# A change to a kernel

A Trainium2 kernel in raw Bass. Each change is traced through the code before it is run; then its result is given, and at the end why.

## The inputs

From the reference program:

~~~python
kernel_name = 'mk_cond_seq_d4_seqx_r8_f13a5c'
~~~

The reference program's inputs, by name, type and shape:

~~~text
x: float32 [2, 512, 144]
cond_1152: float32 [2, 144]
L0_cond_Wq: float32 [144, 144]
L0_cond_Wk: float32 [144, 144]
L0_cond_Wv: float32 [144, 144]
L0_cond_Wp: float32 [144, 144]
L0_cond_bp: float32 [144]
L0_cond_W1: float32 [144, 576]
L0_cond_b1: float32 [576]
L0_cond_W2: float32 [576, 144]
L0_cond_b2: float32 [144]
L0_cond_Wa: float32 [144, 864]
L0_cond_ba: float32 [864]
L1_cond_w_qkv: float32 [144, 432]
L1_cond_b_qkv: float32 [432]
L1_cond_w_proj: float32 [144, 144]
L1_cond_b_proj: float32 [144]
L1_cond_w_fc1: float32 [144, 576]
L1_cond_b_fc1: float32 [576]
L1_cond_w_fc2: float32 [576, 144]
L1_cond_b_fc2: float32 [144]
L1_cond_w_ada: float32 [144, 864]
L1_cond_b_ada: float32 [864]
L2_cond_W_qkv: float32 [144, 432]
L2_cond_b_qkv: float32 [432]
L2_cond_W_proj: float32 [144, 144]
L2_cond_b_proj: float32 [144]
L2_cond_W_fc1: float32 [144, 576]
L2_cond_b_fc1: float32 [576]
L2_cond_W_fc2: float32 [576, 144]
L2_cond_b_fc2: float32 [144]
L2_cond_W_ada: float32 [144, 864]
L2_cond_b_ada: float32 [864]
L3_cond_ln1_w: float32 [144]
L3_cond_ln1_b: float32 [144]
L3_cond_wq: float32 [144, 144]
L3_cond_wk: float32 [144, 144]
L3_cond_wv: float32 [144, 144]
L3_cond_wo: float32 [144, 144]
L3_cond_wo_b: float32 [144]
L3_cond_ln2_w: float32 [144]
L3_cond_ln2_b: float32 [144]
L3_cond_fc1_w: float32 [144, 576]
L3_cond_fc1_b: float32 [576]
L3_cond_fc2_w: float32 [576, 144]
L3_cond_fc2_b: float32 [144]
L3_cond_ada_w: float32 [144, 864]
L3_cond_ada_b: float32 [864]
~~~

## The kernel

This version passes the check below. Parts that the changes do not touch are left out, as marked.

~~~python
from contextlib import ExitStack
import concourse.bass as bass
from concourse import mybir
F32 = mybir.dt.float32
F32R = mybir.dt.float32r
BF16 = mybir.dt.bfloat16
ACT = mybir.ActivationFunctionType
ALU = mybir.AluOpType
AX_X = mybir.AxisListType.X
P = 128
LAYERS = 4
B, T, D = 2, 512, 144
HEADS = 16
HD = D // HEADS
HID = 4 * D
TT = T // P
QUAD = 4
GROUPS = HEADS // QUAD
DREM = D - P
REM = 3 * DREM + 2
SROWS = 3 * HD
MROW = SROWS
PADD = 32
SUM = 2 * HD
HT = -(-HID // P)
HLAST = HID - (HT - 1) * P
AT = {"copy": 1, "recip0": 2, "recip1": 2, "norm0": 3, "proj0": 4, "recip2": 3, "recip3": 4, "norm1": 5, "proj1": 6,
      "xhat": 8, "spread": 9, "w1": 10, "w20": 13, "w21": 14, "next_xhat": 16, "entry": 17, "stack": 29}
ENTRY = (1, 2, 3, 4, 8, 9, 10, 11, 6, 7)
GG0 = (6, 7, 8, 9, 11, 10, 13)
MOD, GATES = (1, 3, 5), (2, 4, 6, 8)
FIRST_LEAD = 10
SHIFT_AFTER = 1
PACE = (1, 0, 1, 0, 1, 0, 1, 1, 0, 1, 2, 2, 1, 2, 2, 1, 1, 1, 1, 1, 1, 1, 1, 1, 1, 1, 1, 1, 1, 1, 1, 1)
FIRST_PACE = (1, 1, 1, 2) + (1,) * 28
UNITS = [(l, b, g) for l in range(LAYERS) for b in range(B) for g in range(GROUPS)]
QUARTERS = TT * len(UNITS)
EPS = (1e-6, 1e-6, 1e-6, 1e-5)
MLP_FUNC = (ACT.Silu, ACT.Gelu_apprx_tanh, ACT.Gelu_apprx_tanh, ACT.Gelu)
NEG = -1e30
MODS = 4
NC = 8 + MODS * B
NR = 2 * GROUPS * P + D + HID
SCALE = HD ** -0.5
class Step:
    def __init__(self, kind, a, bj, n, l=0, b=0, half=0, side=0, gg=0, p=0, u=0, t=0, e=None, m=None):
        self.kind, self.a, self.bj, self.n = kind, a, bj, n
        self.l, self.b, self.half = l, b, half
        self.side, self.gg, self.p = side, gg, p
        self.u, self.t, self.e, self.m = u, t, e, m
def make_plan():
# ... lines 52 to 55 left out
    def add(kind, a=0, bb=0, **k):
        plan.append(Step(kind, jobs["a"], jobs["b"], made.get(kind, 0), **k))
        jobs["a"] += a
        jobs["b"] += bb
        made[kind] = made.get(kind, 0) + 1
        if kind == "split":
            side = "split_k" if k["side"] else "split_q"
            made[side] = made.get(side, 0) + 1
    def chain(l, b):
        at = {}
        def put(key, kind, **k):
            at.setdefault(AT[key], []).append((kind, k))
# ... lines 68 to 88 left out
    def entry(l, b):
        at = {0: [("spread", dict(bb=2, l=l, b=b, half=0))]}
        for i, side in enumerate((0, 1) * GROUPS):
            at.setdefault(ENTRY[i], []).append(("qk", dict(bb=1, l=l, b=b, side=side, gg=i // 2)))
            at.setdefault(ENTRY[i] + 1, []).append(("split", dict(b=b, side=side, gg=i // 2)))
        for p in range(2):
            at.setdefault(ENTRY[8 + p], []).append(("v", dict(bb=1, l=l, b=b, p=p)))
        return at
    def place(first, pieces):
        for h, steps in pieces.items():
            dense.setdefault(first + h, []).extend(steps)
    dense = {}
    add("stats", b=0)
    add("mod", l=0)
    add("stack", l=0)
    add("xhat", l=0, b=0, half=0)
    first = entry(0, 0)
    for h in sorted(first):
        if h <= ENTRY[3] + 1:
            for kind, k in first[h]:
                add(kind, **k)
        else:
            dense.setdefault(h - ENTRY[3] - 10, []).extend(first[h])
    for l in range(1, LAYERS):
        dense.setdefault(MOD[l - 1] - FIRST_LEAD, []).append(("mod", dict(l=l)))
    for l in range(LAYERS):
        dense.setdefault(GATES[l] - FIRST_LEAD, []).append(("gates", dict(a=1, l=l)))
    place(-3, {0: [("stats", dict(b=1))]})
    place(1, {0: [("xhat", dict(l=0, b=1, half=0)), ("stack", dict(l=1))]})
    place(2, entry(0, 1))
    for l in range(LAYERS):
        for b in range(B):
            own = 8 * GROUPS * (B * l + b)
            place(own + 17, {0: [("copy", dict(b=b, gg=0))], GG0[0]: [("shuffle", dict(gg=0))]})
            for p in range(TT):
                place(own + 17, {GG0[1 + p]: [("recip", dict(p=p))]})
                if p % 2:
                    place(own + 17, {GG0[5 + p // 2]: [("norm", dict(l=l, b=b, gg=0, p=p // 2))]})
            place(own + 32, chain(l, b))
    maxima = shifts = owed = 0
# ... lines 129 to 155 left out
        if e is not None and h in exps_last:
            add("exp", **exps)
    return plan
def span(l, tile):
    return P * tile if l == 0 else 0
def program(nc, A, out):
    plan = make_plan()
    ctx = ExitStack()
    with ctx:
        def sb(name, shape, dt=F32):
            return ctx.enter_context(nc.sbuf_tensor(name, shape, dt))
        def sem(name):
            return ctx.enter_context(nc.semaphore(name))
        X = sb("X", [P, B * TT, D])
        w_qk = sb("w_qk", [P, 2, 2, GROUPS, P])
        w_v = sb("w_v", [P, LAYERS, D])
        w_1 = sb("w_1", [P, 2, HID])
        raw_r = sb("raw_r", [REM, NR])
        w_r = sb("w_r", [REM, 2, NR], F32R)
        w_2 = sb("w_2", [P, LAYERS, HT, D])
        w_p = sb("w_p", [P, LAYERS, 2, D])
        cB = sb("cB", [P, B, D])
        sB = sb("sB", [P, B, D + 1])
# ... lines 179 to 182 left out
        sTb = sb("sTb", [P, B, P])
        sRb = sb("sRb", [P, B, P])
        mod = sb("mod", [P, LAYERS, MODS, B])
# ... lines 186 to 195 left out
        half = sb("half", [P, TT])
        Qs = sb("Qs", [P, B, GROUPS, T], F32R)
        Ks = sb("Ks", [P, B, GROUPS, T], F32R)
        Qz = sb("Qz", [P, 2, QUAD, T], F32R)
        Kz = sb("Kz", [P, 2, QUAD, T], F32R)
        V = sb("V", [P, B, TT, HEADS, PADD])
        probs = sb("probs", [P, 2 * QUAD, T])
        NM = MODS * (D + 1)
        flat = probs[:, :, :].rearrange("p a b -> p (a b)")
        adaT = flat[:, 0:LAYERS * NM].rearrange("p (l n) -> p l n", l=LAYERS)
        ada = flat[:, LAYERS * NM:LAYERS * (NM + 2 * D)].rearrange("p (l n) -> p l n", l=LAYERS)
        prod1 = flat[:, LAYERS * (NM + 2 * D):LAYERS * (NM + 2 * D) + NM]
        part = sb("part", [P, 2, T], F32R)
        full = sb("full", [P, 2, T])
        nmr = sb("nmr", [P, TT])
        mx = sb("mx", [P, TT, QUAD])
        mrow = sb("mrow", [P, TT, P], BF16)
        ctxS = sb("ctxS", [P, T])
        ctxN = sb("ctxN", [P, 2, T])
        flat = ctxN[:, :, :].rearrange("p a b -> p (a b)")
        adar = flat[:, 0:2 * D]
        prod0 = flat[:, 2 * D:2 * D + NM]
        sums = sb("sums", [P, T])
        tmp = sb("tmp", [P, TT, D])
        st = sb("st", [P, TT, 6])
        mv = sb("mv", [P, TT, 2])
        ve = sb("ve", [P, TT])
        rstd = sb("rstd", [P, TT])
        XE = 180
        xe = sb("xe", [P, TT, XE])
        hmain = sb("hmain", [P, T])
        yrem = sb("yrem", [REM, T])
        hrnd = sb("hrnd", [REM, T], F32R)
        hrem = sb("hrem", [REM, T], F32R)
        hid = sb("hid", [P, HT, T])
        adaT3 = hid[:, :, :].rearrange("p a b -> p (a b)")[0:3 * DREM, 0:LAYERS * NM].rearrange(
            "p (l n) -> p l n", l=LAYERS)
        ringA = ctx.enter_context(nc.psum_tensor("ringA", [P, 2, 2, T], F32))
        ringB = ctx.enter_context(nc.psum_tensor("ringB", [P, 3, T], F32))
        ctxP = ctx.enter_context(nc.psum_tensor("ctxP", [P, T], F32))
        small_in = sem("small_in")
        x_in = sem("x_in")
        w_in = [sem(f"w_in{l}") for l in range(LAYERS)]
        raw_in = sem("raw_in")
        c_in = sem("c_in")
        ada_in = [sem(f"ada_in{l}") for l in range(LAYERS)]
        gate_in = sem("gate_in")
        prod_ok = sem("prod_ok")
        prod_used = sem("prod_used")
        cleared = sem("cleared")
        consts_ok = sem("consts_ok")
        pool_ops = sem("pool_ops")
        dve_ops = sem("dve_ops")
        silu_c = sem("silu_c")
        silu_b = sem("silu_b")
        mod_ok = sem("mod_ok")
        w_rounded = sem("w_rounded")
        w_ok = sem("w_ok")
        a_ready, a_free = sem("a_ready"), sem("a_free")
        b_ready, b_free = sem("b_ready"), sem("b_free")
        qk_ok = sem("qk_ok")
        xmain_ok = sem("xmain_ok")
        nmr_ok = sem("nmr_ok")
        apart_zero = sem("apart_zero")
        qz_in = [sem(f"qz_in{i}") for i in range(2)]
        kz_in = [sem(f"kz_in{i}") for i in range(2)]
        mrow_ok = sem("mrow_ok")
        pv_done = sem("pv_done")
        ctx_free = sem("ctx_free")
        norm_ok = sem("norm_ok")
        stats_ok = sem("stats_ok")
        rstd_ok = sem("rstd_ok")
        xhat_ok = sem("xhat_ok")
        hrem_ok = sem("hrem_ok")
        x_done = sem("x_done")
        stored = sem("stored")
# ... lines 272 to 284 left out
        gates_done = max(s.a + 1 for s in plan if s.kind == "gates")
# ... lines 286 to 289 left out
        n_ada = [0] * LAYERS
        n_raw = [0]
        n_gate = [0]
# ... lines 293 to 295 left out
        def load(eng, semaphore, dst, src, counter, i=0):
            eng.dma_start(dst, src).then_inc(semaphore, 16)
            counter[i] += 16
        def load_qkr(eng, l):
            if l >= 2:
                eng.wait_ge(b_ready, qk_done[l - 2, B - 1])
            if l > 0:
                eng.wait_ge(w_ok, l)
            load(eng, raw_in, raw_r[:, :], A["w_r"][l], n_raw)
            load(eng, w_in[l], w_qk[:, l % 2, :, :, :].rearrange("p s g c -> p (s g c)"), A["w_qk"][l], n_w, l)
        def load_w1(eng, l):
            if l >= 2:
                eng.wait_ge(b_ready, w1_done[l - 2, B - 1])
            load(eng, w_in[l], w_1[:, l % 2, :], A["w_1"][l], n_w, l)
        def load_rest(eng, l):
            load(eng, w_in[l], w_v[:, l, :], A["w_v"][l], n_w, l)
            load(eng, w_in[l], w_p[:, l, :, :], A["w_p"][l], n_w, l)
            load(eng, w_in[l], w_2[:, l, :, :], A["w_2"][l], n_w, l)
        def load_ada(eng, l):
            load(eng, ada_in[l], adaT[:, l, :], A["adaT_main"][l], n_ada, l)
            load(eng, ada_in[l], adaT3[:, l, :], A["adaT_rem"][l], n_ada, l)
        @block.sync
        def _(sp):
            x_v = A["x"].rearrange("b (t p) d -> p (b t) d", p=P)
            load_ada(sp, 0)
            sp.dma_start(X[:, :, :], x_v).then_inc(x_in, 16)
            load_qkr(sp, 0)
            for l in range(1, LAYERS):
                load_ada(sp, l)
            load(sp, gate_in, ada, A["ada_main"], n_gate)
            load(sp, gate_in, adar, A["ada_rem"], n_gate)
            load_rest(sp, 0)
            load_w1(sp, 0)
            def apart(what, u):
                l, b, g = UNITS[u]
                src, dst, sems, side = (Qs, Qz, qz_in, 0) if what == "q" else (Ks, Kz, kz_in, 1)
                sp.wait_ge(qk_ok, qk_job[l, b, side, g].n + 1)
                if u < 2:
                    sp.wait_ge(apart_zero, 1)
                elif what == "q":
                    sp.wait_ge(a_ready, scores_before[4 * (u - 2) + 3])
                else:
                    sp.wait_ge(b_ready, exps_before[4 * (u - 2) + 3])
                for j in range(QUAD):
                    rows = slice(PADD * j, PADD * (j + 1))
                    sp.dma_start(dst[rows, u % 2, j, :].bitcast(F32),
                                 src[rows, b, g, :].bitcast(F32)).then_inc(sems[u % 2], 16)
            requested = projected = stacked = 0
            moved = {"q": 0, "k": 0}
            split, used = {"q": 0, "k": 0}, {"q": 0, "k": 0}
            for s in plan:
                if s.kind == "split":
                    split["qk"[s.side]] += 1
                elif s.kind == "max" and s.m % TT == TT - 1 and s.p == 1:
                    used["q"] += 1
                elif s.kind == "exp" and s.e is not None and s.e % TT == TT - 1 and s.p == 1:
                    used["k"] += 1
                for what in "qk":
                    while moved[what] < min(split[what], used[what] + 2):
                        apart(what, moved[what])
                        moved[what] += 1
                if s.kind == "stack" and s.l + 1 < LAYERS and s.l < 1:
                    load_qkr(sp, s.l + 1)
                    load_w1(sp, s.l + 1)
                    for l in range(1, LAYERS):
                        load_rest(sp, l)
                    requested = 2
                projected += s.kind == "qk" and s.b == B - 1 and s.gg == GROUPS - 1 and s.side == 1
                stacked += s.kind == "stack"
                if 2 <= requested < min(projected + 2, stacked + 1, LAYERS):
                    load_qkr(sp, requested)
                    requested += 1
                if s.kind == "w1" and s.b == B - 1 and s.p == HT - 1 and s.l + 2 < LAYERS:
                    load_w1(sp, s.l + 2)
            out_v = out.rearrange("b (t p) d -> p (b t) d", p=P)
            half_batch = TT // 2
            for i in range(2 * B):
                tiles = slice(i * half_batch, (i + 1) * half_batch)
                sp.wait_ge(x_done, i + 1)
                sp.dma_start(out_v[:, tiles, :], X[:, tiles, :]).then_inc(stored, 16)
            sp.wait_ge(stored, 2 * B * 16)
        @block.scalar
        def _(act):
# ... lines 379 to 384 left out
            load(act, small_in, modr[3 * DREM:REM, :, :, :].rearrange("p a b c -> p (a b c)"),
                 A["modones"], n_small)
            act.wait_ge(c_in, n_c[0])
            nc.scalar.activation(sB[:, :, 0:D], cB[:, :, :], ACT.Silu).then_inc(silu_c, 1)
            nc.scalar.activation(sT[:, :], cT[:, :], ACT.Silu).then_inc(silu_c, 1)
            nc.scalar.activation(sR[:, :], cR[:, :], ACT.Silu).then_inc(silu_c, 1)
            for s in plan:
                if s.kind == "exp" and s.e is not None:
# ... lines 393 to 395 left out
                    base = min(q0, T - 2 * P)
                    for i in range(2):
                        job = s.bj + i
                        j = 2 * s.p + i
                        act.wait_ge(b_ready, job + 1)
                        if s.e < 2 and j == 0:
                            act.wait_ge(a_ready, gates_done)
                            act.wait_ge(mod_ok, LAYERS)
                        if s.e >= 2:
                            act.wait_ge(pv_done, s.e - 1)
                        nc.scalar.activation(probs[:, QUAD * (s.e % 2) + j, q0:T],
                                             ringB[:, job % 3, q0 - base:T - base],
                                             ACT.Exp, scale=SCALE).then_inc(b_free, 1)
                elif s.kind == "spread":
                    v0 = 2 * s.half
                    act.wait_ge(mod_ok, s.l + 1)
                    act.wait_ge(b_ready, s.bj + 1)
                    if s.n >= 1:
                        act.wait_ge(hrem_ok, s.n)
                    for to in (yrem, hrnd):
                        last = nc.scalar.activation(to[:, :], ringB[0:REM, s.bj % 3, :], ACT.Identity,
# ... lines 417 to 420 left out
                    nc.scalar.activation(hmain[:, :], ringB[:, (s.bj + 1) % 3, :], ACT.Identity,
                                         scale=mod[:, s.l, v0 + 1, s.b:s.b + 1],
                                         bias=mod[:, s.l, v0, s.b:s.b + 1]).then_inc(b_free, 1)
                elif s.kind == "stack":
                    act.wait_ge(raw_in, 16 * (s.l + 1))
                    if s.l >= 2:
                        act.wait_ge(b_ready, w1_done[s.l - 2, B - 1])
                    nc.scalar.activation(w_r[:, s.l % 2, :], raw_r[:, :], ACT.Copy).then_inc(w_rounded, 1)
                elif s.kind == "qk":
                    act.wait_ge(b_ready, s.bj + 1)
                    if s.n >= 2:
                        act.wait_ge(qk_ok, s.n - 1)
                    nc.scalar.activation(part[:, s.n % 2, :], ringB[:, s.bj % 3, :], ACT.Copy)
                    nc.scalar.activation(full[:, s.n % 2, :], ringB[:, s.bj % 3, :], ACT.Copy).then_inc(b_free, 1)
                elif s.kind == "xhat":
                    act.wait_ge(nmr_ok, s.n + 1)
                    if s.n >= 1:
                        act.wait_ge(b_ready, ln_steps[s.n - 1].bj + 2)
                    for tt in range(TT):
                        last = nc.scalar.activation(xe[:, tt, 0:P], X[:, s.b * TT + tt, 0:P], ACT.Identity,
                                                    scale=rstd[:, tt:tt + 1], bias=nmr[:, tt:tt + 1])
                    last.then_inc(xmain_ok, 1)
                elif s.kind == "v":
                    act.wait_ge(b_ready, s.bj + 1)
                    if s.n == 0:
                        act.wait_ge(cleared, 1)
                    for k in range(2):
                        tt = 2 * s.p + k
# ... lines 449 to 453 left out
                                last = nc.scalar.activation(V[:, s.b, tt, h0:h0 + QUAD, HD * sx:HD * sx + HD],
                                                            src[:, sx], ACT.Copy)
                    last.then_inc(b_free, 1)
                elif s.kind == "w1":
                    rows = P if s.p < HT - 1 else HLAST
                    act.wait_ge(b_ready, s.bj + 1)
                    nc.scalar.activation(hid[0:rows, s.p, :], ringB[0:rows, s.bj % 3, :],
                                         MLP_FUNC[s.l]).then_inc(b_free, 1)
        @block.gpsimd
        def _(pool):
            done = [0]
            def then(ins):
                done[0] += 1
                return ins.then_inc(pool_ops, 1)
            def settled():
                pool.wait_ge(pool_ops, done[0])
            then(nc.gpsimd.memset(half[:, :], -0.5))
            then(nc.gpsimd.memset(sB[:, :, D:D + 1], 1.0))
            then(nc.gpsimd.memset(xe[:, :, D + 2 * DREM:XE], 0.0))
            for m in (ident, identb, maskS, maskT):
                then(nc.gpsimd.memset(m[:, :], 0.0))
            settled()
            for m in (ident, identb):
                then(nc.gpsimd.affine_select(out=m[:, :], in_=m[:, :], compare_op=ALU.not_equal, fill=1.0,
                                             base=0, pattern=[[-1, P]], channel_multiplier=1))
            then(nc.gpsimd.affine_select(out=maskS[:, :], in_=maskS[:, :], compare_op=ALU.is_ge, fill=NEG,
                                         base=0, pattern=[[-1, P]], channel_multiplier=1))
            then(nc.gpsimd.affine_select(out=maskT[:, :], in_=maskT[:, :], compare_op=ALU.is_ge, fill=NEG,
                                         base=0, pattern=[[1, P]], channel_multiplier=-1))
            settled()
            nc.gpsimd.memset(hid[HLAST:HLAST + 1, HT - 1, :], 1.0).then_inc(consts_ok, 1)
            pool.wait_ge(consts_ok, 1)
            def products(l):
                pool.wait_ge(ada_in[l], n_ada[l])
                for b in range(B):
                    if l:
                        pool.wait_ge(prod_used, B * (l - 1) + b + 1)
                    s_b = sB[:, b, :].rearrange("p (a k) -> p a k", a=1).broadcast_to([P, MODS, D + 1])
                    nc.gpsimd.tensor_tensor((prod0, prod1)[b].rearrange("p (v k) -> p v k", v=MODS),
                                            adaT[:, l, :].rearrange("p (v k) -> p v k", v=MODS), s_b,
                                            ALU.mult).then_inc(prod_ok, 1)
            def power(s):
                pool.wait_ge(stats_ok, s.n + 1)
                if s.n >= 1:
                    pool.wait_ge(xhat_ok, s.n)
                    pool.wait_ge(xmain_ok, s.n)
                nc.gpsimd.tensor_tensor(rstd[:, :], ve[:, :], half[:, :], ALU.pow).then_inc(rstd_ok, 1)
            pool.wait_ge(silu_c, 3)
            products(0)
            power(plan_xhat[0])
            then(nc.gpsimd.memset(V[:, :, :, :, HD:PADD], 0.0))
            then(nc.gpsimd.memset(V[:, :, :, :, 0:HD], 0.0))
            settled()
            for b in range(B):
                for sx in range(2):
                    v = V[:, b, :, :, SUM + sx:SUM + sx + 1].rearrange("p t (g s j) c -> p s (t g) (j c)", g=2, s=2)
                    then(nc.gpsimd.memset(v[:, sx], 1.0))
            settled()
            nc.gpsimd.memset(mrow[:, :, :], 0.0).then_inc(cleared, 1)
            then(nc.gpsimd.memset(Qz[:, :, :, :].bitcast(F32), 0.0))
            nc.gpsimd.memset(Kz[:, :, :, :].bitcast(F32), 0.0).then_inc(apart_zero, 1)
            for s in plan:
                if s.kind == "xhat" and s.n >= 1:
                    power(s)
                elif s.kind == "mod" and s.l >= 1:
                    products(s.l)
        @block.vector
        def _(dve):
            done = [0]
            def then(ins):
                done[0] += 1
                return ins.then_inc(dve_ops, 1)
            def settled():
                dve.wait_ge(dve_ops, done[0])
            dve.wait_ge(silu_c, 3)
            dve.wait_ge(consts_ok, 1)
            dve.wait_ge(small_in, n_small[0])
            then(nc.vector.tensor_scalar(sR[:, :], sR[:, :], consts[:, 4:5], consts[:, 5:6], ALU.mult, ALU.add))
# ... lines 532 to 535 left out
            def modulation(s):
                dve.wait_ge(ada_in[s.l], n_ada[s.l])
                for b in range(B):
                    for i, buf in enumerate((ctxS, sums)):
                        n = 2 * (D + 1)
                        s_b = sB[0:3 * DREM, b, :].rearrange("p (a k) -> p a k", a=1).broadcast_to(
                            [3 * DREM, 2, D + 1])
                        then(nc.vector.tensor_tensor(
                            buf[0:3 * DREM, 0:n].rearrange("p (v k) -> p v k", v=2),
                            adaT3[:, s.l, i * n:(i + 1) * n].rearrange("p (v k) -> p v k", v=2), s_b, ALU.mult))
                        shares[i] = done[0]
                    for i, buf in enumerate((ctxS, sums)):
                        dve.wait_ge(dve_ops, shares[i])
                        then(nc.vector.tensor_reduce(
                            modr[0:3 * DREM, s.l, 2 * i:2 * i + 2, b],
                            buf[0:3 * DREM, 0:n].rearrange("p (v k) -> p v k", v=2), AX_X, ALU.add))
                    dve.wait_ge(prod_ok, B * s.l + b + 1)
                    nc.vector.tensor_reduce(
                        mod[:, s.l, :, b], (prod0, prod1)[b].rearrange("p (v k) -> p v k", v=MODS),
                        AX_X, ALU.add).then_inc(prod_used, 1)
                    settled()
                dve.wait_ge(prod_used, B * (s.l + 1))
                plus = consts[:, 8:8 + MODS * B]
                for rows, dst in ((P, mod), (3 * DREM, modr)):
                    cols = dst[0:rows, s.l, :, :].rearrange("p v b -> p (v b)")
# ... lines 561 to 572 left out
            def statistics(b, tiles):
                for tt in tiles:
                    then(nc.vector.bn_stats(st[:, tt, :], X[:, b * TT + tt, :]))
            def aggregate(tiles):
                for tt in tiles:
                    then(nc.vector.bn_aggr(mv[:, tt, :], st[:, tt, :]))
            def variances(l):
                nc.vector.tensor_scalar(ve[:, :], mv[:, :, 1], EPS[l], None, ALU.add).then_inc(stats_ok, 1)
# ... lines 581 to 596 left out
            def residual(s, h):
# ... lines 598 to 619 left out
                if s.p == 1:
                    dve.wait_ge(dve_ops, first)
                    aggregate((0, 1))
                    dve.wait_ge(dve_ops, added[0])
                    statistics(s.b, tiles)
                    settled()
                    aggregate(tiles)
                    settled()
                    variances(s.l + h)
            shares = [0, 0]
            added = [0]
            shuffled = [0]
            inverted = [0]
            copies = 0
            norms = 0
            for s in plan:
                if s.kind == "stats":
                    dve.wait_ge(x_in, 16)
                    if s.n > 0:
                        dve.wait_ge(xhat_ok, s.n)
# ... lines 640 to 685 left out
                elif s.kind == "spread":
                    dve.wait_ge(b_free, s.bj + 1)
                    nc.vector.scalar_tensor_tensor(out=hrem[:, :], in0=hrnd[:, :].bitcast(F32),
                                                   scalar=consts[0:REM, 2:3], in1=yrem[:, :],
                                                   op0=ALU.mult, op1=ALU.add).then_inc(hrem_ok, 1)
                elif s.kind == "split":
                    dve.wait_ge(b_free, qk_steps[s.n].bj + 1)
                    dst = (Ks if s.side else Qs)[:, s.b, s.gg, :]
                    nc.vector.scalar_tensor_tensor(out=dst, in0=part[:, s.n % 2, :].bitcast(F32),
                                                   scalar=consts[:, s.side:s.side + 1],
                                                   in1=full[:, s.n % 2, :], op0=ALU.mult,
                                                   op1=ALU.add).then_inc(qk_ok, 1)
                elif s.kind == "copy":
                    dve.wait_ge(pv_done, 8 * (copies + 1))
                    if norms:
                        dve.wait_ge(norm_ok, norms)
                    nc.vector.tensor_copy(ctxS[:, :], ctxP[:, :]).then_inc(ctx_free, 1)
                    copies += 1
                elif s.kind == "shuffle":
                    dve.wait_ge(ctx_free, copies)
                    mask = [SUM + 1 if HD <= i < 2 * HD or i == SUM + 1 else SUM for i in range(PADD)]
                    then(nc.vector.stream_shuffle(sums[:, :], ctxS[:, :], mask))
                    shuffled[0] = done[0]
                elif s.kind == "recip":
                    cols = slice(s.p * P, (s.p + 1) * P)
                    dve.wait_ge(dve_ops, shuffled[0])
                    then(nc.vector.reciprocal(sums[:, cols], sums[:, cols]))
                    inverted[0] = done[0]
                elif s.kind == "norm":
                    cols = slice(s.p * 2 * P, (s.p + 1) * 2 * P)
                    dve.wait_ge(dve_ops, inverted[0])
                    nc.vector.tensor_tensor(ctxN[:, s.gg, cols], ctxS[:, cols], sums[:, cols],
                                            ALU.mult).then_inc(norm_ok, 1)
                    norms += 1
                elif s.kind == "proj":
# ... lines 721 to 724 left out
        def _(pe):
            def mm(out_, lhsT, rhs, start, stop):
                return nc.tensor.matmul(out_, lhsT, rhs, start=start, stop=stop)
            def claim_a(job):
                if job >= 2:
                    pe.wait_ge(a_free, job - 1)
            def claim_b(job):
                if job >= 3:
                    pe.wait_ge(b_free, job - 2)
            C_V = 2 * GROUPS * P
            C_1 = C_V + D
            def weights(s):
                pe.wait_ge(w_ok, s.l + 1)
                pe.wait_ge(w_in[s.l], n_w[s.l])
            pe.wait_ge(silu_b, 1)
            pe.wait_ge(silu_c, 3)
            for s in plan:
                if s.kind == "gates":
                    claim_a(s.a)
                    pe.wait_ge(gate_in, n_gate[0])
                    rows = slice(PADD * s.l, PADD * s.l + DREM + 1)
                    for h in range(2):
                        for b in range(B):
                            k, at = divmod(h * B + b, 3)
                            o = ringA[:, s.a % 2, k, at * D:(at + 1) * D]
                            mm(o, sTb[:, b, :], ada[:, s.l, h * D:(h + 1) * D], True, False)
                            last = mm(o, sRb[rows, b, :], adar[rows, h * D:(h + 1) * D], False, True)
                    last.then_inc(a_ready, 1)
                elif s.kind == "shift":
                    claim_a(s.a)
                    pe.wait_ge(mrow_ok, s.u + 1)
                    for qt in range(TT):
                        last = mm(ringA[:, s.a % 2, 0, qt * P:(qt + 1) * P], mrow[:, qt, :], identb[:, :], True, True)
                    last.then_inc(a_ready, 1)
                elif s.kind == "exp":
                    def score_t(i):
# ... lines 761 to 854 left out
                elif s.kind == "w1":
                    ln = ln_job[s.l, s.b, 1]
                    weights(s)
                    pe.wait_ge(b_free, ln.bj + 2)
                    pe.wait_ge(hrem_ok, ln.n + 1)
                    m = s.p
                    rows = P if m < HT - 1 else HLAST
                    claim_b(s.bj)
                    o = ringB[0:rows, s.bj % 3, :]
                    mm(o, w_1[:, s.l % 2, m * P:m * P + rows], hmain[:, :], True, False)
                    last = mm(o, w_r[:, s.l % 2, C_1 + m * P:C_1 + m * P + rows], hrem[:, :], False, True)
                    last.then_inc(b_ready, 1)
                elif s.kind == "w2":
                    claim_a(s.a)
                    pe.wait_ge(b_free, w1_done[s.l, s.b])
                    for i in range(2):
                        tt = 2 * s.p + i
                        o = ringA[:, s.a % 2, 0, i * D:(i + 1) * D]
                        for k in range(HT):
                            rows = P if k < HT - 1 else HLAST + 1
                            last = mm(o, hid[0:rows, k, tt * P:(tt + 1) * P], w_2[0:rows, s.l, k, :],
                                      k == 0, k == HT - 1)
                    last.then_inc(a_ready, 1)
def kernel(**inputs):
    import numpy as np
    import concourse.bacc as bacc
    from concourse.bass_utils import run_bass_kernel_spmd as run
    I = {name: np.asarray(a) for name, a in inputs.items()}
# ... lines 883 to 894 left out
    def stack(w):
        s = np.zeros((w.shape[0], HEADS, PADD), w.dtype)
        s[:, :, 0:SROWS] = np.tile(w.reshape(-1, HEADS, HD), (1, 1, 3))
        return s.reshape(-1, HEADS * PADD)
    w_qk = np.stack([np.concatenate([stack(a[0:P, 0:D]), stack(a[0:P, D:2 * D])], 1) for a in qkv])
# ... lines 900 to 907 left out
    w_v = np.stack([a[0:P, 2 * D:] for a in qkv])
    w_1 = np.stack([w[0:P] for w in w1])
    w_2 = np.zeros((LAYERS, P, HT, D), np.float32)
    w_p = np.zeros((LAYERS, P, 2, D), np.float32)
    both = [np.concatenate([a, v[None]], 0).reshape(D + 1, 6, D) for a, v in zip(wa, ba)]
    adaT = np.stack([a[:, [0, 1, 3, 4]].transpose(2, 1, 0).reshape(D, MODS * (D + 1)) for a in both])
    gates = np.stack([a[:, [2, 5]].reshape(D + 1, 2 * D) for a in both], 1)
    ada_rem = np.zeros((P, 2 * D), np.float32)
    c_rem = np.zeros((P, B), np.float32)
    for l in range(LAYERS):
        for k in range(HT):
            rows = w2[l][k * P:(k + 1) * P]
            w_2[l, 0:rows.shape[0], k] = rows
        w_2[l, HLAST, HT - 1] = b2[l]
        for h in range(HEADS):
            g, j = divmod(h, QUAD)
            at = PADD * j + HD * (g % 2)
            w_p[l, at:at + HD, g // 2] = wp[l][h * HD:(h + 1) * HD]
        w_p[l, SUM, 0] = bp[l]
        ada_rem[PADD * l:PADD * l + DREM + 1] = gates[P:, l]
        c_rem[PADD * l:PADD * l + DREM] = I["cond_1152"].T[P:D]
    ln = np.stack([I["L3_cond_ln1_b"], I["L3_cond_ln1_w"], I["L3_cond_ln2_b"], I["L3_cond_ln2_w"]], 1)
    ln_rem = np.concatenate([ln[P:D]] * 3 + [np.zeros((2, 4), np.float32)], 0)
    consts = np.zeros((P, NC), np.float32)
    for j in range(QUAD):
        consts[PADD * j + 2 * HD:PADD * j + 3 * HD, 0] = -1.0
# ... lines 934 to 941 left out
    modones = np.zeros((2, LAYERS, MODS, B), np.float32)
    modones[:, :, 0::2, :] = 1.0
    nc = bacc.Bacc("TRN2", target_bir_lowering=False, num_devices=1)
    arrays, args = {}, {}
    for name, a in {"x": I["x"], "c_main": I["cond_1152"].T[0:P], "c_rem": c_rem, "ln_main": ln[0:P],
                    "ln_rem": ln_rem, "w_qk": w_qk, "w_r": w_r, "w_v": w_v, "w_1": w_1, "w_2": w_2, "w_p": w_p,
                    "ada_main": gates[0:P], "ada_rem": ada_rem, "adaT_main": adaT[:, 0:P],
                    "adaT_rem": np.concatenate([adaT[:, P:]] * 3, 1), "c": I["cond_1152"], "consts": consts,
                    "modones": modones.reshape(2, LAYERS * MODS * B)}.items():
        a = np.ascontiguousarray(a)
        arrays[f"in_{name}"] = a
        args[name] = nc.dram_tensor(f"in_{name}", a.shape, mybir.dt.from_np(a.dtype), kind="ExternalInput").ap()
    out = nc.dram_tensor("out_x", (B, T, D), F32, kind="ExternalOutput").ap()
# ... lines 955 to 957 left out
~~~

## The check

Each version is built for the chip and then run in the instruction-level simulator with its race detector on. The run must end, and the outputs must be finite and agree with the reference within bounds. A version can fail by a data race, a semaphore race, a deadlock, NaN or inf, wrong values, a read of memory that it has not written, or a refusal by the build. The simulator fills memory that was never written with NaN and refuses most reads of bytes that still belong to an earlier tile.

## Change 1, to the kernel above

~~~diff
--- before.py
+++ after.py
@@ -27,8 +27,8 @@
 AT = {"copy": 1, "recip0": 2, "recip1": 2, "norm0": 3, "proj0": 4, "recip2": 3, "recip3": 4, "norm1": 5, "proj1": 6,
       "xhat": 8, "spread": 9, "w1": 10, "w20": 13, "w21": 14, "next_xhat": 16, "entry": 17, "stack": 29}
 ENTRY = (1, 2, 3, 4, 8, 9, 10, 11, 6, 7)
-GG0 = (6, 7, 8, 9, 11, 10, 13)
-MOD, GATES = (1, 3, 5), (2, 4, 6, 8)
+GG0 = (0, 7, 8, 9, 11, 10, 13)
+MOD, GATES, STACK1 = (6, 10, 14), (8, 12, 16, 20), 30
 FIRST_LEAD = 10
 SHIFT_AFTER = 1
 PACE = (1, 0, 1, 0, 1, 0, 1, 1, 0, 1, 2, 2, 1, 2, 2, 1, 1, 1, 1, 1, 1, 1, 1, 1, 1, 1, 1, 1, 1, 1, 1, 1)
@@ -100,8 +100,8 @@
     dense = {}
     add("stats", b=0)
     add("mod", l=0)
+    add("xhat", l=0, b=0, half=0)
     add("stack", l=0)
-    add("xhat", l=0, b=0, half=0)
     first = entry(0, 0)
     for h in sorted(first):
         if h <= ENTRY[3] + 1:
@@ -110,16 +110,18 @@
         else:
             dense.setdefault(h - ENTRY[3] - 10, []).extend(first[h])
     for l in range(1, LAYERS):
-        dense.setdefault(MOD[l - 1] - FIRST_LEAD, []).append(("mod", dict(l=l)))
+        dense.setdefault(MOD[l - 1], []).append(("mod", dict(l=l)))
     for l in range(LAYERS):
-        dense.setdefault(GATES[l] - FIRST_LEAD, []).append(("gates", dict(a=1, l=l)))
+        dense.setdefault(GATES[l], []).append(("gates", dict(a=1, l=l)))
     place(-3, {0: [("stats", dict(b=1))]})
-    place(1, {0: [("xhat", dict(l=0, b=1, half=0)), ("stack", dict(l=1))]})
+    place(1, {0: [("xhat", dict(l=0, b=1, half=0))]})
+    place(STACK1, {0: [("stack", dict(l=1))]})
     place(2, entry(0, 1))
     for l in range(LAYERS):
         for b in range(B):
             own = 8 * GROUPS * (B * l + b)
-            place(own + 17, {0: [("copy", dict(b=b, gg=0))], GG0[0]: [("shuffle", dict(gg=0))]})
+            place(own + 17, {0: [("copy", dict(b=b, gg=0))]})
+            place(own + 17, {GG0[0]: [("shuffle", dict(gg=0))]})
             for p in range(TT):
                 place(own + 17, {GG0[1 + p]: [("recip", dict(p=p))]})
                 if p % 2:
@@ -201,10 +203,8 @@
         V = sb("V", [P, B, TT, HEADS, PADD])
         probs = sb("probs", [P, 2 * QUAD, T])
         NM = MODS * (D + 1)
-        flat = probs[:, :, :].rearrange("p a b -> p (a b)")
-        adaT = flat[:, 0:LAYERS * NM].rearrange("p (l n) -> p l n", l=LAYERS)
-        ada = flat[:, LAYERS * NM:LAYERS * (NM + 2 * D)].rearrange("p (l n) -> p l n", l=LAYERS)
-        prod1 = flat[:, LAYERS * (NM + 2 * D):LAYERS * (NM + 2 * D) + NM]
+        tmp_flat = sb("tmp", [P, NM])
+        tmp = tmp_flat[:, 0:TT * D].rearrange("p (t d) -> p t d", d=D)
         part = sb("part", [P, 2, T], F32R)
         full = sb("full", [P, 2, T])
         nmr = sb("nmr", [P, TT])
@@ -214,9 +214,8 @@
         ctxN = sb("ctxN", [P, 2, T])
         flat = ctxN[:, :, :].rearrange("p a b -> p (a b)")
         adar = flat[:, 0:2 * D]
-        prod0 = flat[:, 2 * D:2 * D + NM]
+        prods = (flat[:, 2 * D:2 * D + NM], tmp_flat[:, :])
         sums = sb("sums", [P, T])
-        tmp = sb("tmp", [P, TT, D])
         st = sb("st", [P, TT, 6])
         mv = sb("mv", [P, TT, 2])
         ve = sb("ve", [P, TT])
@@ -228,8 +227,11 @@
         hrnd = sb("hrnd", [REM, T], F32R)
         hrem = sb("hrem", [REM, T], F32R)
         hid = sb("hid", [P, HT, T])
-        adaT3 = hid[:, :, :].rearrange("p a b -> p (a b)")[0:3 * DREM, 0:LAYERS * NM].rearrange(
-            "p (l n) -> p l n", l=LAYERS)
+        adaT = hid[:, :, :].rearrange("p a b -> p (a b)")[:, 0:LAYERS * NM].rearrange("p (l n) -> p l n", l=LAYERS)
+        adaT3 = [(probs[:, :, :] if l == 0 else w_2[:, l, :, :]).rearrange("p a b -> p (a b)")[0:3 * DREM, 0:NM]
+                 for l in range(LAYERS)]
+        gates_w = [w_1[:, 1, 0:2 * D]] + [
+            w_qk[:, 1, :, :, :].rearrange("p a b c -> p (a b c)")[:, i * 2 * D:(i + 1) * 2 * D] for i in range(3)]
         ringA = ctx.enter_context(nc.psum_tensor("ringA", [P, 2, 2, T], F32))
         ringB = ctx.enter_context(nc.psum_tensor("ringB", [P, 3, T], F32))
         ctxP = ctx.enter_context(nc.psum_tensor("ctxP", [P, T], F32))
@@ -241,6 +243,7 @@
         ada_in = [sem(f"ada_in{l}") for l in range(LAYERS)]
         gate_in = sem("gate_in")
         prod_ok = sem("prod_ok")
+        ones_ok = sem("ones_ok")
         prod_used = sem("prod_used")
         cleared = sem("cleared")
         consts_ok = sem("consts_ok")
@@ -262,6 +265,7 @@
         mrow_ok = sem("mrow_ok")
         pv_done = sem("pv_done")
         ctx_free = sem("ctx_free")
+        sums_ok = sem("sums_ok")
         norm_ok = sem("norm_ok")
         stats_ok = sem("stats_ok")
         rstd_ok = sem("rstd_ok")
@@ -313,7 +317,7 @@
             load(eng, w_in[l], w_2[:, l, :, :], A["w_2"][l], n_w, l)
         def load_ada(eng, l):
             load(eng, ada_in[l], adaT[:, l, :], A["adaT_main"][l], n_ada, l)
-            load(eng, ada_in[l], adaT3[:, l, :], A["adaT_rem"][l], n_ada, l)
+            load(eng, ada_in[l], adaT3[l], A["adaT_rem"][l], n_ada, l)
         @block.sync
         def _(sp):
             x_v = A["x"].rearrange("b (t p) d -> p (b t) d", p=P)
@@ -322,7 +326,8 @@
             load_qkr(sp, 0)
             for l in range(1, LAYERS):
                 load_ada(sp, l)
-            load(sp, gate_in, ada, A["ada_main"], n_gate)
+            for l in range(LAYERS):
+                load(sp, gate_in, gates_w[l], A["ada_main"][l], n_gate)
             load(sp, gate_in, adar, A["ada_rem"], n_gate)
             load_rest(sp, 0)
             load_w1(sp, 0)
@@ -354,12 +359,14 @@
                     while moved[what] < min(split[what], used[what] + 2):
                         apart(what, moved[what])
                         moved[what] += 1
-                if s.kind == "stack" and s.l + 1 < LAYERS and s.l < 1:
-                    load_qkr(sp, s.l + 1)
-                    load_w1(sp, s.l + 1)
+                if s.kind == "gates" and s.l == LAYERS - 1:
+                    sp.wait_ge(a_ready, gates_done)
+                    load_qkr(sp, 1)
+                    load_w1(sp, 1)
+                    requested = 2
                     for l in range(1, LAYERS):
+                        sp.wait_ge(mod_ok, l + 1)
                         load_rest(sp, l)
-                    requested = 2
                 projected += s.kind == "qk" and s.b == B - 1 and s.gg == GROUPS - 1 and s.side == 1
                 stacked += s.kind == "stack"
                 if 2 <= requested < min(projected + 2, stacked + 1, LAYERS):
@@ -399,8 +406,7 @@
                         j = 2 * s.p + i
                         act.wait_ge(b_ready, job + 1)
                         if s.e < 2 and j == 0:
-                            act.wait_ge(a_ready, gates_done)
-                            act.wait_ge(mod_ok, LAYERS)
+                            act.wait_ge(mod_ok, 1)
                         if s.e >= 2:
                             act.wait_ge(pv_done, s.e - 1)
                         nc.scalar.activation(probs[:, QUAD * (s.e % 2) + j, q0:T],
@@ -432,6 +438,13 @@
                         act.wait_ge(qk_ok, s.n - 1)
                     nc.scalar.activation(part[:, s.n % 2, :], ringB[:, s.bj % 3, :], ACT.Copy)
                     nc.scalar.activation(full[:, s.n % 2, :], ringB[:, s.bj % 3, :], ACT.Copy).then_inc(b_free, 1)
+                elif s.kind == "copy":
+                    act.wait_ge(pv_done, 8 * (s.n + 1))
+                    if s.n:
+                        act.wait_ge(norm_ok, 2 * s.n)
+                    if s.n == 0:
+                        act.wait_ge(mod_ok, LAYERS)
+                    nc.scalar.activation(ctxS[:, :], ctxP[:, :], ACT.Copy).then_inc(ctx_free, 1)
                 elif s.kind == "xhat":
                     act.wait_ge(nmr_ok, s.n + 1)
                     if s.n >= 1:
@@ -457,6 +470,8 @@
                 elif s.kind == "w1":
                     rows = P if s.p < HT - 1 else HLAST
                     act.wait_ge(b_ready, s.bj + 1)
+                    if s.n == 0:
+                        act.wait_ge(ones_ok, 1)
                     nc.scalar.activation(hid[0:rows, s.p, :], ringB[0:rows, s.bj % 3, :],
                                          MLP_FUNC[s.l]).then_inc(b_free, 1)
         @block.gpsimd
@@ -468,7 +483,6 @@
             def settled():
                 pool.wait_ge(pool_ops, done[0])
             then(nc.gpsimd.memset(half[:, :], -0.5))
-            then(nc.gpsimd.memset(sB[:, :, D:D + 1], 1.0))
             then(nc.gpsimd.memset(xe[:, :, D + 2 * DREM:XE], 0.0))
             for m in (ident, identb, maskS, maskT):
                 then(nc.gpsimd.memset(m[:, :], 0.0))
@@ -481,7 +495,7 @@
             then(nc.gpsimd.affine_select(out=maskT[:, :], in_=maskT[:, :], compare_op=ALU.is_ge, fill=NEG,
                                          base=0, pattern=[[1, P]], channel_multiplier=-1))
             settled()
-            nc.gpsimd.memset(hid[HLAST:HLAST + 1, HT - 1, :], 1.0).then_inc(consts_ok, 1)
+            nc.gpsimd.memset(sB[:, :, D:D + 1], 1.0).then_inc(consts_ok, 1)
             pool.wait_ge(consts_ok, 1)
             def products(l):
                 pool.wait_ge(ada_in[l], n_ada[l])
@@ -489,7 +503,7 @@
                     if l:
                         pool.wait_ge(prod_used, B * (l - 1) + b + 1)
                     s_b = sB[:, b, :].rearrange("p (a k) -> p a k", a=1).broadcast_to([P, MODS, D + 1])
-                    nc.gpsimd.tensor_tensor((prod0, prod1)[b].rearrange("p (v k) -> p v k", v=MODS),
+                    nc.gpsimd.tensor_tensor(prods[b].rearrange("p (v k) -> p v k", v=MODS),
                                             adaT[:, l, :].rearrange("p (v k) -> p v k", v=MODS), s_b,
                                             ALU.mult).then_inc(prod_ok, 1)
             def power(s):
@@ -517,6 +531,10 @@
                     power(s)
                 elif s.kind == "mod" and s.l >= 1:
                     products(s.l)
+                    if s.l == LAYERS - 1:
+                        pool.wait_ge(prod_ok, B * LAYERS)
+                        nc.gpsimd.memset(hid[HLAST:HLAST + 1, HT - 1, :], 1.0).then_inc(ones_ok, 1)
+                        pool.wait_ge(ones_ok, 1)
         @block.vector
         def _(dve):
             done = [0]
@@ -542,7 +560,7 @@
                             [3 * DREM, 2, D + 1])
                         then(nc.vector.tensor_tensor(
                             buf[0:3 * DREM, 0:n].rearrange("p (v k) -> p v k", v=2),
-                            adaT3[:, s.l, i * n:(i + 1) * n].rearrange("p (v k) -> p v k", v=2), s_b, ALU.mult))
+                            adaT3[s.l][:, i * n:(i + 1) * n].rearrange("p (v k) -> p v k", v=2), s_b, ALU.mult))
                         shares[i] = done[0]
                     for i, buf in enumerate((ctxS, sums)):
                         dve.wait_ge(dve_ops, shares[i])
@@ -551,7 +569,7 @@
                             buf[0:3 * DREM, 0:n].rearrange("p (v k) -> p v k", v=2), AX_X, ALU.add))
                     dve.wait_ge(prod_ok, B * s.l + b + 1)
                     nc.vector.tensor_reduce(
-                        mod[:, s.l, :, b], (prod0, prod1)[b].rearrange("p (v k) -> p v k", v=MODS),
+                        mod[:, s.l, :, b], prods[b].rearrange("p (v k) -> p v k", v=MODS),
                         AX_X, ALU.add).then_inc(prod_used, 1)
                     settled()
                 dve.wait_ge(prod_used, B * (s.l + 1))
@@ -630,7 +648,6 @@
             added = [0]
             shuffled = [0]
             inverted = [0]
-            copies = 0
             norms = 0
             for s in plan:
                 if s.kind == "stats":
@@ -695,20 +712,16 @@
                                                    scalar=consts[:, s.side:s.side + 1],
                                                    in1=full[:, s.n % 2, :], op0=ALU.mult,
                                                    op1=ALU.add).then_inc(qk_ok, 1)
-                elif s.kind == "copy":
-                    dve.wait_ge(pv_done, 8 * (copies + 1))
+                elif s.kind == "shuffle":
+                    dve.wait_ge(ctx_free, s.n + 1)
                     if norms:
                         dve.wait_ge(norm_ok, norms)
-                    nc.vector.tensor_copy(ctxS[:, :], ctxP[:, :]).then_inc(ctx_free, 1)
-                    copies += 1
-                elif s.kind == "shuffle":
-                    dve.wait_ge(ctx_free, copies)
                     mask = [SUM + 1 if HD <= i < 2 * HD or i == SUM + 1 else SUM for i in range(PADD)]
-                    then(nc.vector.stream_shuffle(sums[:, :], ctxS[:, :], mask))
-                    shuffled[0] = done[0]
+                    nc.vector.stream_shuffle(sums[:, :], ctxS[:, :], mask).then_inc(sums_ok, 1)
+                    shuffled[0] = s.n + 1
                 elif s.kind == "recip":
                     cols = slice(s.p * P, (s.p + 1) * P)
-                    dve.wait_ge(dve_ops, shuffled[0])
+                    dve.wait_ge(sums_ok, shuffled[0])
                     then(nc.vector.reciprocal(sums[:, cols], sums[:, cols]))
                     inverted[0] = done[0]
                 elif s.kind == "norm":
@@ -747,7 +760,7 @@
                         for b in range(B):
                             k, at = divmod(h * B + b, 3)
                             o = ringA[:, s.a % 2, k, at * D:(at + 1) * D]
-                            mm(o, sTb[:, b, :], ada[:, s.l, h * D:(h + 1) * D], True, False)
+                            mm(o, sTb[:, b, :], gates_w[s.l][:, h * D:(h + 1) * D], True, False)
                             last = mm(o, sRb[rows, b, :], adar[rows, h * D:(h + 1) * D], False, True)
                     last.then_inc(a_ready, 1)
                 elif s.kind == "shift":
@@ -866,6 +879,7 @@
                     last.then_inc(b_ready, 1)
                 elif s.kind == "w2":
                     claim_a(s.a)
+                    pe.wait_ge(ones_ok, 1)
                     pe.wait_ge(b_free, w1_done[s.l, s.b])
                     for i in range(2):
                         tt = 2 * s.p + i
@@ -911,7 +925,7 @@
     w_p = np.zeros((LAYERS, P, 2, D), np.float32)
     both = [np.concatenate([a, v[None]], 0).reshape(D + 1, 6, D) for a, v in zip(wa, ba)]
     adaT = np.stack([a[:, [0, 1, 3, 4]].transpose(2, 1, 0).reshape(D, MODS * (D + 1)) for a in both])
-    gates = np.stack([a[:, [2, 5]].reshape(D + 1, 2 * D) for a in both], 1)
+    gates = np.stack([a[:, [2, 5]].reshape(D + 1, 2 * D) for a in both])
     ada_rem = np.zeros((P, 2 * D), np.float32)
     c_rem = np.zeros((P, B), np.float32)
     for l in range(LAYERS):
@@ -924,7 +938,7 @@
             at = PADD * j + HD * (g % 2)
             w_p[l, at:at + HD, g // 2] = wp[l][h * HD:(h + 1) * HD]
         w_p[l, SUM, 0] = bp[l]
-        ada_rem[PADD * l:PADD * l + DREM + 1] = gates[P:, l]
+        ada_rem[PADD * l:PADD * l + DREM + 1] = gates[l, P:]
         c_rem[PADD * l:PADD * l + DREM] = I["cond_1152"].T[P:D]
     ln = np.stack([I["L3_cond_ln1_b"], I["L3_cond_ln1_w"], I["L3_cond_ln2_b"], I["L3_cond_ln2_w"]], 1)
     ln_rem = np.concatenate([ln[P:D]] * 3 + [np.zeros((2, 4), np.float32)], 0)
@@ -945,7 +959,7 @@
     arrays, args = {}, {}
     for name, a in {"x": I["x"], "c_main": I["cond_1152"].T[0:P], "c_rem": c_rem, "ln_main": ln[0:P],
                     "ln_rem": ln_rem, "w_qk": w_qk, "w_r": w_r, "w_v": w_v, "w_1": w_1, "w_2": w_2, "w_p": w_p,
-                    "ada_main": gates[0:P], "ada_rem": ada_rem, "adaT_main": adaT[:, 0:P],
+                    "ada_main": gates[:, 0:P], "ada_rem": ada_rem, "adaT_main": adaT[:, 0:P],
                     "adaT_rem": np.concatenate([adaT[:, P:]] * 3, 1), "c": I["cond_1152"], "consts": consts,
                     "modones": modones.reshape(2, LAYERS * MODS * B)}.items():
         a = np.ascontiguousarray(a)
~~~

### Trace

1. Hunks in order.
- Constants: `GG0[0]` 6→0; `MOD` (6,10,14) and `GATES` (8,12,16,20) lose the `FIRST_LEAD` subtraction; `STACK1`=30.
- Plan: first xhat precedes stack 0; mods, gates and stack 1 move later; shuffle shares slot own+17 with copy.
- Buffers: `tmp` becomes a view of `tmp_flat` [P,580]; `prods` = (ctxN columns 288..868, `tmp_flat`); `adaT` moves into `hid`; `adaT3[0]` into `probs`, `adaT3[1..3]` into `w_2[:, l]`; `gates_w` into `w_1[:,1]` and `w_qk[:,1]`.
- Semaphores: `ones_ok`, `sums_ok` are new.
- Sync: four gate loads; the layer 1 to 3 weight loads hang on gates 3.
- Scalar: exp waits `mod_ok` 1; the ctxP copy arrives here; the first w1 waits `ones_ok`.
- Pool: the sB ones carry `consts_ok`; the hid ones row follows products(3).
- Vector: copy leaves; shuffle waits `ctx_free` and increments `sums_ok`.
- Tensor: gates read `gates_w`; w2 waits `ones_ok`.
- Host: `gates` is stacked layer first.

2. Shapes. NM = 4*145 = 580. `adaT` needs 4*580 = 2320 columns; hid has 5*512 = 2560. `adaT3[l]` needs 580 of w_2's 5*144 = 720 and of probs' 4096. Each `gates_w` is 288 wide; three take 864 of w_qk's 2*4*128 = 1024 columns, and one takes 288 of w_1's 576. prod0 ends at 868 of ctxN's 1024. `tmp` uses 576 of 580. Growth is 16 bytes per partition. All slices fit.

3. Host data. `gates` is (4,145,288). `gates[:, 0:P]` is (4,128,288), so `A["ada_main"][l]` matches [128,288]. `gates[l, P:]` is 17 rows, matching `PADD*l + DREM + 1`. `gate_in` counts 5*16 = 80 through `n_gate`, read by PE after the sync function is traced. The values agree.

4. Does the ones row in hid collide with adaT? Row 64, columns 2048..2559, overlaps layer 3 of adaT (1740..2319). Pool writes it after `pool.wait_ge(prod_ok, B * LAYERS)`, that is 8 increments, all products complete. DVE no longer reads hid in modulation. The first write of hid by w1 waits `ones_ok` 1, and the product reads precede that. w2 reads row 64 after `pe.wait_ge(ones_ok, 1)`. Ordered.

5. Removed consts_ok meaning. DVE waits `consts_ok` before reading sB; pool now puts the sB ones there, after `settled()` covered ident, masks, half and xe. Pool waits on it itself before products(0). ACT writes sB columns 0..143 only, the memset column 144. The memory is disjoint and the reader waits stand.

6. probs slot. DMA writes `adaT3[0]` in rows 0..47, columns 0..579, slots 0 and 1. DVE reads it in modulation(0) after `ada_in[0]`. The first exp (e=0, p=0, j=0) waits `mod_ok` 1. Products of that read are reduced before `settled()`, and the `mod_ok` increment lies in the hidden end of modulation, after it. The dropped `a_ready` wait protected `ada` in probs, which has moved. Nothing remains to protect.

7. w_2 reuse. `load_rest(sp, l)` for l=1..3 now follows `sp.wait_ge(mod_ok, l + 1)`, so modulation(l) has read its share. `load_rest(sp, 0)` writes w_2[:,0], which has no alias.

8. Gate weights. `load_qkr(sp, 1)` overwrites w_qk[:,1], `load_w1(sp, 1)` w_1[:,1], both after `sp.wait_ge(a_ready, gates_done)`. a_ready is raised once per A job by one engine whose matmuls, the Trainium skill says, start and complete in program order, so the count covers all four gates. Nothing else writes those slots earlier. Closed by that wait.

9. Can sync block itself there? Gates 3 sits at slot 20, modulation 3 at 14. Splits that precede gates 3 have had their `apart` issued by the loop above this test, or wait on `used`, which itself advances in plan order. PE therefore needs nothing later from sync to reach gates 3. Pool's products(3) need `prod_used` from modulation(2), slot 10. Progress holds.

10. Stack 1. The request at gates 3 (slot 20) raises raw_in to 32; ACT's stack 1 at slot 30 waits 32. `load_qkr(1)` waits `w_ok` 1 from stack 0. Layer 1's first entry is at 32+17 = 49, after 30. Then `requested`=2: projected is 1 from slot 2+11 = 13, stacked becomes 2 at slot 30, so min(3,3,4) admits layer 2 there; it waits `w_ok` 2. The chain agrees.

11. adar and ctxN. adar holds columns 0..287; PE reads it at gates until slot 20. The first norm writes ctxN[:,0,0:256] at 17+10 = 27. What orders it? Printed ACT code has no gates branch, GpSimd cannot read PSUM, so DVE drains the gates; that branch is in the hidden vector lines. DVE passes gates 3 before norm 0, and its drain must wait for `a_ready`. prod0 at columns 288..867 was last read by modulation 3 on DVE at slot 14, and pool's last write preceded that read.

12. ctxS now has two writers. Modulation uses ctxS on DVE; ACT copy 0 waits `mod_ok` LAYERS. Copy n waits `norm_ok` 2*n: copy 1 at slot 33 waits 2, norms at slots 27 and 30; copy 2 at 49 waits 4, chain norms at 35 and 37. Each norm follows its shuffle through `sums_ok` and the reciprocals, so the earlier shuffle read is covered too. The last copy, n=15, waits 30 in the same way.

13. sums. Shuffle n waits `ctx_free` n+1 and all earlier norms, then raises `sums_ok`; recip waits `shuffled[0]` = n+1. The norm reads ctxS after that chain. Shuffle n is counted by kind; the gg=1 shuffle sits in chain, which is left out. The same counts fit one shuffle per copy.

14. Copy on ScalarE: reading fp32 PSUM and writing fp32 SBUF is legal. PE's reuse of ctxP still goes by `ctx_free`, raised once per copy.

15. Does ACT's copy stop the exps that pv needs? Copy 0 at slot 17 waits pv_done 8, pv of e=7, whose exp is at slot 15. ACT's exp e=9 at slot 18 already waits pv_done e-1 = 8. So the copy asks for that value about one step early. A deadlock would need PE to put pv 7 behind scores that need an exp after the copy. PE's order is partly left out (score_t), so this stays the open hazard.

16. tmp. Pool writes `tmp_flat` in products(1) from slot 6, perhaps ahead of DVE. Each b=1 product waits `prod_used`. Residual, the natural user of tmp, comes after slot 32, past modulation 3's read. Whether normalise touches tmp is left out; printed ACT xhat lines use xe, X, rstd and nmr only.

17. Weighing. No printed line leaves an alias unordered. The riskiest new access is DVE scratch reused by ACT, ctxS, closed by `act.wait_ge(mod_ok, LAYERS)`; next hid, closed by `ones_ok`. Residual risks are a deadlock through the copy's place on ACT and a hidden use of tmp. The forecast is a pass.

Verdict before the run: it passes the check (chance of passing: 76 in 100).

### Result

The version passed the check.

## Why change 1 passed

A near version failed with a data race:

~~~text
RaceCondition: Serialization hazard (Pool instruction with Q7 core 0 writing SBUF partitions 64-79 then Pool instruction with Q7 core 4 writing SBUF partitions 64-79): the earlier instruction is Pool instruction #36 and engine Pool is only synchronized with Pool instructions through #35 when the current instruction issues; two Q7 cores both reading, or both writing, the same 16 SBUF partitions at the same time can corrupt data and hang the Pool engine (seen on trn2 hardware). Make the Pool engine wait for the earlier instruction's completion before it issues the current one.
Earlier instruction:
[cut]
~~~

From that version to this one:

~~~diff
--- before.py
+++ after.py
@@ -535,4 +535,5 @@
                         pool.wait_ge(prod_ok, B * LAYERS)
                         nc.gpsimd.memset(hid[HLAST:HLAST + 1, HT - 1, :], 1.0).then_inc(ones_ok, 1)
+                        pool.wait_ge(ones_ok, 1)
         @block.vector
         def _(dve):
~~~

The version holds where Pool's new memset follows products(3). HLAST = 576 - 4*128 = 64, so `hid[HLAST:HLAST + 1, HT - 1, :]` starts at partition 64. Cores are counted from the operand's start, so core 0 writes it. An operand starting at 0 has partitions 64-79 served by core 4.

Before the memset, `pool.wait_ge(prod_ok, B * LAYERS)` waits for all 8 products, core 4's part included. After it, `pool.wait_ge(ones_ok, 1)` holds Pool until the memset has completed. `power` waits only on `stats_ok`, `xhat_ok` and `xmain_ok`, none of which the memset increments.

The near version lacks only that last wait. Its message has core 0 then core 4 writing partitions 64-79, with Pool synchronized one instruction short of the earlier one. Core 0 on those partitions fits the memset. The later instruction is likely the next `power`, whose `rstd` starts at 0; the message does not name it.

The rule comes from the message; the Trainium skill says consecutive Pool instructions are no barrier between Q7 cores. The earlier kernel had `settled()` before this memset and `pool.wait_ge(consts_ok, 1)` after it; now that pair guards the sB memset. No chip run is shown.

The trace in hindsight. The forecast was right, but the step that decided it, 4, closed only the overlaps in hid of adaT, w1, w2 and the ones row. It named row 64, but never counted the Q7 cores from that start partition or took up the memset's next Pool neighbour, so the line that matters went unremarked; step 17 ranked ctxS first.

Step 16 is false in "Each b=1 product waits `prod_used`": under `if l:` the products of layer 0 do not wait; those of layers 1 to 3 do. Its conclusion about `tmp` rested on left-out normalise and residual lines. Steps 6 and 11 leaned on hidden modulation and gates lines, 13 on chain, 15 on score_t.

The pass settles, for the simulator, the copy deadlock doubt of step 15 and the hidden `tmp` use.

To carry over. When a Pool write starting at a nonzero partition moves between other Pool instructions, count the cores from each operand's start, and check for a completion wait both before and after it.
